# A change to a kernel

A Trainium2 kernel in raw Bass. Each change is traced through the code before it is run; then its result is given, and at the end why.

## The inputs

From the reference program:

~~~python
kernel_name = 'mk_audio_tower_d2_tok_audfeat768_r4_24239d'
~~~

The reference program's inputs, by name, type and shape:

~~~text
x: float32 [4, 64, 750]
L0_tok_w_t3: float32 [1, 4, 3]
L0_tok_b_t3: float32 [1]
L0_tok_w_c3: float32 [1, 4, 3]
L0_tok_b_c3: float32 [1]
L0_tok_w_t5: float32 [1, 4, 5]
L0_tok_b_t5: float32 [1]
L0_tok_w_c5: float32 [1, 4, 5]
L0_tok_b_c5: float32 [1]
L0_tok_w_t7: float32 [1, 4, 7]
L0_tok_b_t7: float32 [1]
L0_tok_w_c7: float32 [1, 4, 7]
L0_tok_b_c7: float32 [1]
L0_attn_Wq: float32 [192, 192]
L0_attn_Wk: float32 [192, 192]
L0_attn_Wv: float32 [192, 192]
L0_attn_Wo: float32 [192, 192]
L0_ffn_norm_w: float32 [192]
L0_ffn_router_w: float32 [8, 192]
L0_ffn_gate_w: float32 [8, 384, 192]
L0_ffn_up_w: float32 [8, 384, 192]
L0_ffn_down_w: float32 [8, 192, 384]
L1_attn_wq: float32 [192, 768]
L1_attn_wk: float32 [192, 768]
L1_attn_wv: float32 [192, 768]
L1_attn_wproj: float32 [768, 192]
L1_attn_bproj: float32 [192]
L1_attn_rk_v: float32 [30, 64]
L1_attn_rk_h: float32 [30, 64]
L1_attn_rv_v: float32 [30, 64]
L1_attn_rv_h: float32 [30, 64]
L1_ffn_Ws: float32 [192, 8]
L1_ffn_bs: float32 [8]
L1_ffn_W1: float32 [8, 192, 768]
L1_ffn_b1: float32 [8, 768]
L1_ffn_W2: float32 [8, 768, 192]
L1_ffn_b2: float32 [8, 192]
~~~

## The kernel

This version passes the check below. Parts that the changes do not touch are left out, as marked.

~~~python
import itertools
import numpy as np
import concourse.bass as bass
from concourse import mybir
from contextlib import ExitStack
F32 = mybir.dt.float32
F32R = mybir.dt.float32r
I32 = mybir.dt.int32
U32 = mybir.dt.uint32
ALU = mybir.AluOpType
ACT = mybir.ActivationFunctionType
AX = mybir.AxisListType
# ... lines 13 to 15 left out
CH, P = 6, 125
NT = B * CH
# ... lines 18 to 72 left out
        self.eng, self.sem, self.n = eng, sem, 0
# ... lines 74 to 88 left out
NE, SLOT = 8, 128
BEHIND = 5
BELOW = 23424
def token_mixer_and_attention(nc, keep, A, h, ident, W4, st, w1, wr, row):
    ctx = ExitStack()
    with ctx:
        def sb(name, shape, dt=F32):
            return ctx.enter_context(nc.sbuf_tensor(name, shape, dt))
        def sem(name):
            return keep.enter_context(nc.semaphore(name))
# ... lines 99 to 134 left out
        S = sb("S", [128, L])
# ... lines 136 to 172 left out
        s_w1, s_wh = [sem(f"s_w1_{e}") for e in range(NE)], sem("s_wh")
# ... lines 174 to 177 left out
        def _(sp):
# ... lines 179 to 197 left out
            def first_weights(e):
                sp.dma_start(w1[:, e, 1, :].bitcast(F32), A["m0_w1"][0:128, e]).then_inc(s_w1[e], 16)
                sp.dma_start(w1[0:64, e, 3, :].bitcast(F32), A["m0_w1"][128:E, e]).then_inc(s_w1[e], 16)
# ... lines 201 to 211 left out
        def _(pool):
# ... lines 213 to 235 left out
            for e in range(BEHIND, NE):
                pool.memset(w1[64:128, e, 3, :].bitcast(F32), 0.0)
            pool.memset(w4[64:128, :, 3, :].bitcast(F32), 0.0).then_inc(s_cst, 1)
            pool.wait_ge(s_cst, 2)
            for j in range(3):
                pool.wait_ge(s_w4hi, j + 1)
                pool.tensor_tensor(w4[:, j, 1, :], raw[:, j, 0, :], w4[:, j, 0, :].bitcast(F32), ALU.subtract
                                   ).then_inc(s_w4lo, 1)
                pool.wait_ge(s_w4lo, 2 * j + 1)
                pool.tensor_tensor(w4[0:64, j, 3, :], raw[0:64, j, 1, :], w4[0:64, j, 2, :].bitcast(F32), ALU.subtract
# ... lines 246 to 248 left out
            pool.tensor_tensor(diag[:], ident[0:D, 0:D].unsqueeze(1).broadcast_to([D, 12, D]),
                               rtc[:, 0, :].unsqueeze(2).broadcast_to([D, 12, D]), ALU.mult).then_inc(s_diag, 1)
# ... lines 251 to 253 left out
            for e in range(BEHIND):
                last = pool.memset(w1[64:128, e, 3, :].bitcast(F32), 0.0)
            last.then_inc(s_cst, 1)
            pool.wait_ge(s_cst, 3)
            for t in range(NT):
# ... lines 259 to 261 left out
                pool.tensor_tensor(hk, hk, hm[:, b, c, :].unsqueeze(2).broadcast_to([P, 3, D]), ALU.add
# ... lines 263 to 398 left out
        def _(act):
# ... lines 400 to 433 left out
            def round_weights(e):
                act.wait_ge(s_w1[e], 32)
                nc.scalar.activation(w1[:, e, 0, :], w1[:, e, 1, :].bitcast(F32), ACT.Copy)
                nc.scalar.activation(w1[64:128, e, 2, :], w1[0:64, e, 3, :].bitcast(F32), ACT.Copy)
                nc.scalar.activation(w1[0:64, e, 2, :], w1[0:64, e, 3, :].bitcast(F32), ACT.Copy).then_inc(s_wh, 1)
# ... lines 439 to 445 left out
            for e in range(BEHIND, NE):
                round_weights(e)
            act.wait_ge(s_basis, 1)
            for k in range(3):
                rows, slot = (slice(0, D), slice(D, 2 * D))[k % 2], k // 2
                last = nc.scalar.activation(vu[rows, slot].rearrange("d b i r -> d (b i) r"),
                                            basis[:, k, :, :].rearrange("d b i -> d (b i)").unsqueeze(2).broadcast_to(
# ... lines 453 to 463 left out
            round_weights(0)
            round_weights(1)
            for b in range(B):
# ... lines 467 to 474 left out
                if b < B - 1:
                    round_weights(b + 2)
# ... lines 477 to 483 left out
        def _(dve):
# ... lines 485 to 488 left out
            def rest_of_weights(e, part):
                dve.wait_ge(s_wh, (e - BEHIND) % NE + 1)
                if part == 0:
                    v.tensor_tensor(w1[:, e, 1, :], w1[:, e, 1, :].bitcast(F32), w1[:, e, 0, :].bitcast(F32),
                                    ALU.subtract)
                else:
                    v.tensor_tensor(w1[0:64, e, 3, :], w1[0:64, e, 3, :].bitcast(F32), w1[0:64, e, 2, :].bitcast(F32),
                                    ALU.subtract)
# ... lines 497 to 501 left out
            v.scalar_tensor_tensor(xc.rearrange("p c b d -> p (c b) d"),
                                   rs[:].rearrange("p b c -> p (b c)").unsqueeze(2).broadcast_to([P, NT, D]), -1.0 / D,
# ... lines 504 to 520 left out
            v.tensor_copy(statT[:, :, 1:4, 0:17], statT[:, :, 0:1, 0:17].broadcast_to([P, CH, 3, 17])).then_inc(s_rep, 1)
# ... lines 522 to 532 left out
            link(v.tensor_tensor(rtc[:, 0, :], rtc[:, 0, :], bm[0:D, 0, :], ALU.subtract))
            v.tensor_tensor(rtc[:, 1, :], rtc[:, 0, :], rtc[:, 0, :], ALU.mult).then_inc(s_usq, 1)
            link(v.tensor_copy(basis[:, :, :, 0], rtc[:, 0, :].rearrange("d (b k) -> d k b", k=3)))
            for k in range(3):
                rows, slot = (slice(0, D), slice(D, 2 * D))[k % 2], k // 2
                for a in range(3):
                    v.tensor_copy(qku[rows, 0, slot, :, 3 * a:3 * a + 3],
                                  basis[:, k, :, a:a + 1].broadcast_to([D, B, 3]))
# ... lines 541 to 543 left out
            for b in range(B):
                last = v.scalar_tensor_tensor(
                    hm[:, b], ps[1][0:P, 36 * (b // 2):36 * (b // 2) + 36].rearrange(
                        "p (c z k) -> p c z k", z=2, k=3)[:, :, b % 2, :], 0.5,
                    bm[0:P, 0, 3 * b:3 * b + 3].unsqueeze(1).broadcast_to([P, CH, 3]), ALU.mult, ALU.add)
# ... lines 549 to 554 left out
            link(v.tensor_tensor(ag, hg, mg.unsqueeze(2).broadcast_to([P, NT, 3]), ALU.subtract))
# ... lines 556 to 559 left out
            link(v.tensor_tensor(rs[:], rs[:], v0[0:P, :].unsqueeze(2).broadcast_to([P, B, CH]), ALU.add))
# ... lines 561 to 568 left out
            def product(out, n, a, src):
                link(v.tensor_tensor(pg[:, :, out:out + n], pg[:, :, 1 + a:2 + a].broadcast_to([P, NT, n]),
# ... lines 571 to 584 left out
            rest_of_weights(5, 0)
# ... lines 586 to 594 left out
            rest_of_weights(5, 1)
            for b in range(B):
# ... lines 597 to 600 left out
                for i in range(3):
                    last = v.tensor_tensor(T3[:, i, :].rearrange("r (h e) -> r h e", e=FEAT),
                                           T2[:, b, :].unsqueeze(2).broadcast_to([NR, H0, FEAT]),
                                           ps[(2, 3, 6)[i]][0:NR, 0:E].rearrange("r (h e) -> r h e", e=FEAT), ALU.mult)
                last.then_inc(s_T3, 1)
                rest_of_weights(one, 0)
                rest_of_weights(one, 1)
                if two is not None:
                    rest_of_weights(two, 0)
# ... lines 610 to 614 left out
                if two is not None:
                    rest_of_weights(two, 1)
# ... lines 617 to 623 left out
            for t in range(NT):
# ... lines 625 to 628 left out
                v.tensor_tensor(yn[:, t % 2, :].rearrange("p (h e) -> p h e", e=FEAT),
                                ps[t % 2][0:P, 0:E].rearrange("p (h e) -> p h e", e=FEAT),
                                rden[:, t % 2, :].unsqueeze(2).broadcast_to([P, H0, FEAT]), ALU.mult).then_inc(s_yn, 1)
                if t >= 2:
                    residual(t - 2)
                if t >= 4:
                    statistics(t - 4)
            residual(NT - 2)
            residual(NT - 1)
            for t in range(NT - 4, NT):
                statistics(t)
            dve.wait_ge(s_one, NT)
SLOT_BITS = SLOT.bit_length() - 1
BF16 = mybir.dt.bfloat16
RING = 4
GROUP = 4
SOON = 2
LOADED = 2
LANES = 12
PARTS = 3
FIRST = ((0, 0), (0, 1), (1, 0), (2, 2), (2, 3))
ROUNDED_FIRST = ((0, 0), (1, 0), (2, 2), (0, 1), (2, 3))
BHI, BLO = 64, 65
NTOK = NT * P
ROW_PARTS = (slice(0, 112), slice(112, P))
class Moe:
    def __init__(self, name, top, width, gated):
        self.name, self.top, self.width, self.gated = name, top, width, gated
        self.tiles = (NT * P * top - NE) // SLOT + NE
        self.turns = (self.tiles - 2) // RING
        self.rest = self.tiles - RING * self.turns
        assert 2 <= self.rest
        self.cols = 2 * width if gated else width
        self.kc = width // 128
        self.wide = E if gated else 2 * E
# ... lines 664 to 670 left out
def moe(nc, keep, A, h, ident, cfg, out, st=None, w1=None, wr=None, row=None, room=None, share=None, Y=None,
        s_back=None, mv=None, rstd=None, X=None):
    name, top, S, turns, rest = cfg.name, cfg.top, cfg.tiles, cfg.turns, cfg.rest
    ctx = ExitStack()
    with ctx:
        def sb(n, shape, dt=F32):
            return ctx.enter_context(nc.sbuf_tensor(f"{name}_{n}", shape, dt))
        def sem(n):
            return keep.enter_context(nc.semaphore(f"{name}_{n}"))
        if not cfg.gated:
            sb("w1_room", [128, NE, 4, cfg.cols], F32R)
            wr, row = sb("wr", [96, 2, 32]), sb("row", [P, NE])
        w2 = sb("w2", [128, NE, cfg.kc, E])
        b2 = None if cfg.gated else sb("b2", [128, NE, E])
        n = sb("n", [P, NT, E]) if cfg.gated else None
        with ExitStack() as late:
            lane1 = late.enter_context(nc.sbuf_tensor(f"{name}_lane1", [P, top, NT, SLOT], BF16))
            xg = late.enter_context(nc.sbuf_tensor(f"{name}_xg", [SLOT, RING, cfg.wide], F32))
            y = late.enter_context(nc.sbuf_tensor(f"{name}_y", [SLOT, RING, E], F32))
            hres = None if cfg.gated else late.enter_context(nc.sbuf_tensor(f"{name}_hres", [SLOT, RING, E], F32))
        xn = sb("xn", [P, NT, E])
        if not cfg.gated:
            n = xn
        posi = sb("posi", [P, 2, top, NT], I32)
        at = sb("at", [P, top, NT], BF16)
        lane = sb("lane", [P, top, NT], BF16)
        num_p = sb("num_p", [P, 1])
        num_2 = sb("num_2", [P, 1])
        num_t = sb("num_t", [P, NT], BF16)
        warm = sb("warm", [1, 1])
        iott = sb("iott", [P, S], BF16)
        iotl = sb("iotl", [P, SLOT], BF16)
        padrow = sb("padrow", [128, S])
        who = sb("who", [128, 3, S])
        take = sb("take", [128, RING * (turns + 2)], U32)
        give = sb("give", [128, S], U32)
        rows = sb("rows", [128, RING, 2], U32)
        known = st is not None
        if not known:
            st = sb("st", [P, NT, 6])
        if cfg.gated:
# ... lines 712 to 716 left out
        left = sb("left", [P, NT, NE]) if top == 2 else None
        tmp = sb("tmp", [P, NT, NE])
        oh = sb("oh", [P, top, NT, NE])
        msk = sb("msk", [P, NT, NE])
        pe_ = share if cfg.gated else sb("pe", [P, top, NT])
# ... lines 722 to 736 left out
        posf = sb("posf", [P, top, NT])
# ... lines 738 to 740 left out
        xB = None if cfg.gated else sb("xB", [128, 2, SLOT], F32R)
        part = None if cfg.gated else sb("part", [P, PARTS, NT], BF16)
        prob = None if cfg.gated else sb("prob", [128, S])
        tile0 = None if cfg.gated else sb("tile0", [P, top, NT, S], BF16)
        with ExitStack() as first:
            xnT = first.enter_context(nc.sbuf_tensor(f"{name}_xnT", [96, 2 * GROUP, 2, P], F32))
            lgT = first.enter_context(nc.sbuf_tensor(f"{name}_lgT", [128, NT // GROUP, P], F32))
            bias_hi, bias_lo = (None if cfg.gated else first.enter_context(
                nc.sbuf_tensor(f"{name}_bias_{x}", [NE, cfg.cols], F32R)) for x in ("hi", "lo"))
        with ExitStack() as early:
            def table(n, shape, dt):
                return early.enter_context(nc.sbuf_tensor(f"{name}_{n}", shape, dt))
            tile0 = table("tile0", [P, top, NT, S], BF16) if cfg.gated else tile0
            tile1 = table("tile1", [P, top, NT, 2, S], BF16)
        xT = sb("xT", [128, 2, 3, SLOT], F32R)
        act_g = sb("act_g", [SLOT, cfg.width]) if cfg.gated else None
        hid = sb("hid", [SLOT, cfg.width])
        with ExitStack() as early:
            tileP = None if cfg.gated else early.enter_context(
                nc.sbuf_tensor(f"{name}_tileP", [P, NT, PARTS, S], BF16))
# ... lines 761 to 763 left out
        if Y is None:
            Y = nc.dram_tensor(f"{name}_Y", (top * NTOK + (S + RING) * SLOT, E), F32, kind="Internal").ap()
        psX = ctx.enter_context(nc.psum_tensor(f"{name}_psX", [128, 512], F32))
        psG = [ctx.enter_context(nc.psum_tensor(f"{name}_psG{i}", [128, 2, 512], F32)) for i in range(2)]
        nH = cfg.width // 384
        psH = ctx.enter_context(nc.psum_tensor(f"{name}_psH", [128, nH, 512], F32))
        psY = ctx.enter_context(nc.psum_tensor(f"{name}_psY", [128, 512], F32))
        spare = ctx.enter_context(nc.psum_tensor(f"{name}_spare", [128, 512], F32)) if cfg.gated else psH[:, 1]
        s_in = [sem(f"in{j}") for j in range(RING)]
        s_st = [sem(f"st{j}") for j in range(RING)]
        s_w, s_r, s_z, s_X, s_cst = sem("w"), sem("r"), sem("z"), sem("X"), sem("cst")
        s_v, s_ln, s_sd, s_n = sem("v"), sem("ln"), sem("sd"), sem("n")
        s_xn, s_na, s_wt = (sem(k) if cfg.gated else None for k in ("xn", "na", "wt"))
        s_rt, s_rc, s_lg, s_ls, s_ex, s_m, s_rank, s_pos = (sem(k) for k in (
# ... lines 778 to 785 stand in the diff
            "xt", "xc", "gu", "sg", "h", "ht", "hc", "c", "y"))
        s_part, s_prob, s_b2, s_hr, s_wbr = (None if cfg.gated else sem(k) for k in ("part", "prob", "b2", "hr", "wbr"))
        stored = 16 * len(ROW_PARTS) * (B if cfg.gated else B + 1)
        block = ctx.enter_context(nc.Block())
        @block.sync
        def _(sp):
            if not cfg.gated:
                sp.dma_start(wr[:], A[f"{name}_wr"]).then_inc(s_r, 16)
                sp.dma_start(row[:], A[f"{name}_row"].partition_broadcast(P)).then_inc(s_r, 16)
                sp.dma_start(bias_lo[:].bitcast(F32), A[f"{name}_b1"]).then_inc(s_wb, 16)
                for e in range(LOADED, NE):
                    sp.dma_start(w1[:, e, 1, :].bitcast(F32), A[f"{name}_w1"][0:128, e]).then_inc(s_w1[e], 16)
                    sp.dma_start(w1[0:64, e, 3, :].bitcast(F32), A[f"{name}_w1"][128:E, e]).then_inc(s_w1[e], 16)
# ... lines 799 to 807 left out
            if not cfg.gated:
# ... lines 809 to 811 left out
                for row_, part in ((BHI, bias_hi), (BLO, bias_lo)):
                    sp.dma_start(w1[row_:row_ + 1, :, 3, :].bitcast(F32), part[:].bitcast(F32)).then_inc(s_wbr, 16)
# ... lines 814 to 821 left out
        def _(pool):
# ... lines 823 to 828 left out
            pool.iota(iot128[:], pattern=[[SLOT, NT]], base=0, channel_multiplier=0,
# ... lines 830 to 832 left out
            pool.iota(iotl[:], pattern=[[1, SLOT]], base=0, channel_multiplier=0,
                      allow_small_or_imprecise_dtypes=True)
            pool.iota(num_p[:], pattern=[[0, 1]], base=1, channel_multiplier=1, allow_small_or_imprecise_dtypes=True)
            pool.iota(num_2[:], pattern=[[0, 1]], base=1 + SLOT, channel_multiplier=1,
# ... lines 837 to 839 left out
            pool.iota(padrow[:], pattern=[[SLOT, S]], base=top * NTOK + 1, channel_multiplier=1,
# ... lines 841 to 850 left out
            for j in range(RING):
                row0 = top * NTOK + (S + j) * SLOT
                pool.dma_start(Y[row0:row0 + SLOT, :], zero[:]).then_inc(s_st[j], 16)
            keep.clear_old(pool)
            def gather(j, wanted):
                pool.indirect_dma_start(out=xg[:, j, :], out_offset=None, in_=X,
                                        in_offset=bass.IndirectOffsetOnAxis(ap=wanted, axis=0)
                                        ).then_inc(s_in[j], 16)
            def scatter(j):
                if out is None:
                    pool.indirect_dma_start(
                        out=Y, out_offset=bass.IndirectOffsetOnAxis(ap=rows[:, j, 1:2], axis=0),
                        in_=y[:, j, :], in_offset=None).then_inc(s_st[j], 16)
                else:
                    pool.indirect_dma_start(
# ... lines 866 to 872 stand in the diff
            pool.wait_ge(s_pos, 2)
            with pool.Fori(0, turns) as i:
                for j in range(RING):
                    if cfg.gated:
                        pool.wait_ge(s_xt, RING * i + (j + 1))
                    else:
                        pool.wait_ge(s_hr, RING * i + (j + 1))
                    pool.wait_ge(s_st[j], 16 * i + 16)
                    pool.tensor_copy(rows[:, j, 0:1], take[:, bass.ds(RING * i + (RING + j), 1)]).then_inc(s_col, 1)
                    pool.tensor_copy(rows[:, j, 1:2], give[:, bass.ds(RING * i + j, 1)]).then_inc(s_col, 1)
                    pool.wait_ge(s_col, 2 * RING * i + (2 * j + 2))
                    pool.sem_inc(s_turn, 1)
                    gather(j, rows[:, j, 0:1])
# ... lines 886 to 899 left out
        def _(pe):
# ... lines 901 to 937 left out
            logits_back(NT // GROUP - 2)
            logits_back(NT // GROUP - 1)
            keep_running(ahead_of["rank"])
            pe.wait_ge(s_m, 1)
            pe.wait_ge(s_cst, 1)
            mm = msk[:].rearrange("p t e -> p (t e)")
            nc.tensor.matmul(psG[0][0:P, 0, 0:NT * NE], tri[:], mm, start=True, stop=True)
            nc.tensor.matmul(psG[0][:, 1, 0:NT * NE], ones[0:P, 0:128], mm, start=True, stop=True).then_inc(s_rank, 1)
            keep_running(ahead_of["list"])
            pe.wait_ge(s_who, 1)
            for k in range(top):
                for t in range(NT):
# ... lines 950 to 956 stand in the diff
                                            tile1[:, k, t, :, :].rearrange("p n s -> p (n s)"),
                                            start=(k == 0 and t == 0), stop=(k == top - 1 and t == NT - 1))
            last.then_inc(s_rank, 1)
            def to_columns(buf):
                nc.tensor.transpose(psX[:, 0:SLOT], xg[:, buf, 0:128], ident[:])
                last = nc.tensor.transpose(psX[0:64, SLOT:2 * SLOT], xg[:, buf, 128:E], ident[:])
                last.then_inc(s_xt, 1)
            def first_products(buf, e, order=FIRST):
                half = cfg.cols // 2
# ... lines 966 to 972 stand in the diff
                        last = nc.tensor.matmul(psG[buf][:, g, 0:half], tokens,
                                                w1[0:rows_, bass.ds(e, 1), k, g * half:(g + 1) * half].rearrange(
                                                    "d o f -> d (o f)"),
                                                start=(x == 0), stop=(x == len(FIRST) - 1))
                    last.then_inc(s_gu, 1)
            def probabilities():
                pe.wait_ge(s_part, 1)
                for t in range(NT):
                    last = nc.tensor.matmul(psY[:, 256:256 + PARTS * S], lane1[:, 0, t, :],
                                            tileP[:, t, :, :].rearrange("p n s -> p (n s)"),
                                            start=(t == 0), stop=(t == NT - 1))
                last.then_inc(s_prob, 1)
            for j in range(2):
                keep_running(ahead_of["second" if j else "gather"])
                pe.wait_ge(s_in[j], 16)
                if j:
                    pe.wait_ge(s_xc, 1)
                to_columns(j)
            pe.wait_ge(s_xc, 1)
            pe.wait_ge(s_eid, 1)
            if cfg.gated:
# ... lines 994 to 1000 stand in the diff
            owner = [nc.tensor.alloc_register(f"{name}_owner{j}") for j in range(2)]
            nc.tensor.reg_load(owner[0], eid[0:1, 0:1])
            first_products(0, nc.tensor.snap(owner[0], min_val=0, max_val=NE - 1), FIRST if cfg.gated else ROUNDED_FIRST)
            if not cfg.gated:
                keep_running(ahead_of["shares"])
                probabilities()
                pe.wait_ge(s_w, 16 * (NE + 1))
            def turn(i, count, ahead):
                for j in range(count):
                    if j < ahead:
                        pe.wait_ge(s_in[(j + 2) % RING], 16 * i + 16 * (1 + (j + 2) // RING))
                        pe.wait_ge(s_xc, RING * i + (j + 2))
# ... lines 1013 to 1035 left out
        def _(act):
# ... lines 1037 to 1051 left out
            def round_weights(e):
                if e >= LOADED:
                    act.wait_ge(s_w1[e], 32)
                nc.scalar.activation(w1[:, e, 0, :], w1[:, e, 1, :].bitcast(F32), ACT.Copy)
                nc.scalar.activation(w1[64:128, e, 2, :], w1[0:64, e, 3, :].bitcast(F32), ACT.Copy)
                nc.scalar.activation(w1[0:64, e, 2, :], w1[0:64, e, 3, :].bitcast(F32), ACT.Copy).then_inc(s_wh, 1)
# ... lines 1058 to 1061 left out
                nc.scalar.activation(xnT[:, t % (2 * GROUP), :, :].rearrange("d k p -> d (k p)"),
                                     psG[t % 2][0:96, t // 2 % 2, 0:2 * P], ACT.Copy).then_inc(s_rc, 1)
            def logits_out(g):
                act.wait_ge(s_lt, g + 1)
                nc.scalar.activation(lgT[:, g, :], (psY, psX)[g % 2][:, 0:P], ACT.Copy).then_inc(s_lc, 1)
            for t in range(NT):
                turned(t)
                if t % GROUP == GROUP - 1 and t >= 2 * GROUP - 1:
                    logits_out(t // GROUP - 1)
                if cfg.gated:
                    if t % 2 and t + 5 < NT:
                        normalise(t + 5)
                else:
# ... lines 1075 to 1089 stand in the diff
            if not cfg.gated:
                for e in range(SOON + 1, NE):
                    round_weights(e)
            if cfg.gated:
                act.wait_ge(s_num, 1)
                for t in range(NT):
                    nc.scalar.activation(tile1[:, :, t, 1, :], tile0[:, :, t, :], ACT.Copy, scale=float(t)
                                         ).then_inc(s_wt, 1)
            def columns(buf):
                nc.scalar.activation(xT[:, buf, 0, :], psX[:, 0:SLOT], ACT.Copy)
                if not cfg.gated:
                    nc.scalar.activation(xB[0:64, buf, :], psX[0:64, SLOT:2 * SLOT], ACT.Copy)
                nc.scalar.activation(xT[0:64, buf, 2, :], psX[0:64, SLOT:2 * SLOT], ACT.Copy).then_inc(s_xh, 1)
# ... lines 1103 to 1111 left out
                    else:
                        act.wait_ge(s_gu, 2 * RING * i + (2 * j + 2))
                        act.wait_ge(s_ht, RING * i + (j + 1))
                        nc.scalar.activation(hid[:].rearrange("p (a f) -> p a f", a=2), psG[j % 2][:, :, 0:384],
                                             ACT.Gelu).then_inc(s_h, 1)
                    if j < ahead:
                        act.wait_ge(s_xt, RING * i + (j + 3))
                        columns(j % 2)
            with act.Fori(0, turns) as i:
                turn(i, RING, RING)
            turn(turns, rest, rest - 2)
        @block.vector
        def _(dve):
# ... lines 1125 to 1131 stand in the diff
                                       w1[0:64, e, 2, :].bitcast(F32), ALU.mult, ALU.subtract).then_inc(s_wl, 1)
            def rest_of_tokens(i, j):
                dve.wait_ge(s_xh, RING * i + (j + 1))
                v.tensor_tensor(xT[:, j % 2, 1, :], psX[:, 0:SLOT], xT[:, j % 2, 0, :].bitcast(F32), ALU.subtract)
                v.tensor_tensor(xT[64:128, j % 2, 2, :], psX[0:64, SLOT:2 * SLOT],
                                xT[0:64, j % 2, 2, :].bitcast(F32), ALU.subtract).then_inc(s_xc, 1)
                if not cfg.gated:
                    v.tensor_copy(hres[:, j % RING, :], xg[:, j % RING, E:2 * E]).then_inc(s_hr, 1)
            def normalise(t):
                v.tensor_scalar(n[:, t, :], h[:, t, :], mv[:, t, 0:1], rstd[:, t:t + 1], ALU.subtract,
                                ALU.mult).then_inc(s_n, 1)
            if cfg.gated:
                for t in range(NT):
# ... lines 1145 to 1166 left out
            else:
# ... lines 1168 to 1177 left out
                    v.tensor_scalar(rstd[:, b * CH:(b + 1) * CH], mv[:, b * CH:(b + 1) * CH, 1], EPS, None, ALU.add
                                    ).then_inc(s_ln, 1)
                for b in range(B):
                    if b == 1:
                        statistics(B - 1)
                    if b == 2:
                        spread(B - 1)
                    if b == B - 1:
                        dve.wait_ge(s_sd, 1)
                        link(v.reciprocal(rstd[:, b * CH:(b + 1) * CH], rstd[:, b * CH:(b + 1) * CH]))
                    for t in range(b * CH, (b + 1) * CH):
                        normalise(t)
                dve.wait_ge(s_wb, 17)
# ... lines 1191 to 1198 stand in the diff
            for bank, lo, hi in ((psH[0:P, 0], 0, 4 * GROUP), (psY[0:P], 4 * GROUP, NT)):
                lps = bank[:, 0:32 * (hi - lo)].rearrange("p (t x) -> p t x", x=32)[:, :, 0:NE]
                if cfg.gated:
                    link(v.tensor_copy(lg[:, lo:hi, :], lps))
                else:
                    link(v.tensor_tensor(lg[:, lo:hi, :], lps, row[:].unsqueeze(1).broadcast_to([P, hi - lo, NE]),
                                         ALU.add))
            link(v.tensor_reduce(lm[:], lg[:], AX.X, ALU.max))
            v.tensor_tensor(lg[:], lg[:], lm[:].unsqueeze(2).broadcast_to([P, NT, NE]), ALU.subtract).then_inc(s_ls, 1)
            dve.wait_ge(s_ex, 1)
            pr = lg
            dve.wait_ge(s_z, 2)
            for k in range(top):
                link(v.tensor_reduce(pe_[:, k, :], pr[:], AX.X, ALU.max))
                link(v.tensor_tensor(tmp[:], pr[:], pe_[:, k, :].unsqueeze(2).broadcast_to([P, NT, NE]), ALU.is_equal))
                link(v.scalar_tensor_tensor(tmp[:].rearrange("p t e -> p (t e)"), tmp[:].rearrange("p t e -> p (t e)"),
                                            -float(NE), iotx[:].rearrange("p t e -> p (t e)"), ALU.mult, ALU.add))
                link(v.tensor_reduce(idx[:], tmp[:], AX.X, ALU.min))
                link(v.tensor_tensor(oh[:, k, :, :], tmp[:], idx[:].unsqueeze(2).broadcast_to([P, NT, NE]),
                                     ALU.is_equal))
                if k + 1 < top:
                    link(v.scalar_tensor_tensor(left[:].rearrange("p t e -> p (t e)"),
                                                oh[:, k, :, :].rearrange("p t e -> p (t e)"), -2.0,
                                                lg[:].rearrange("p t e -> p (t e)"), ALU.mult, ALU.add))
                    pr = left
            if top == 2:
# ... lines 1225 to 1231 stand in the diff
            link(v.tensor_tensor_scan(inc[:].rearrange(flat), ones[:], tot[:].rearrange(flat), 0.0, ALU.mult, ALU.add))
            link(v.tensor_tensor(exc[:], inc[:], tot[:], ALU.subtract))
            link(v.tensor_tensor(cnt[:], inc[:, :, NT - 1], exc[:, :, 0], ALU.subtract))
            link(v.tensor_tensor(big[:], cnt[:].unsqueeze(2).broadcast_to([128, NE, NT]),
                                 iot128[:].unsqueeze(1).broadcast_to([128, NE, NT]), ALU.is_gt))
            link(v.tensor_reduce(nt_[:], big[:], AX.X, ALU.add))
            link(v.tensor_tensor_scan(cum[:], ones[:, 0:NE], nt_[:], 0.0, ALU.mult, ALU.add))
            link(v.tensor_tensor(cnt[:], cum[:], nt_[:], ALU.subtract))
            link(v.scalar_tensor_tensor(cnt[:], cnt[:], float(SLOT), exc[:, :, 0], ALU.mult, ALU.subtract))
            link(v.tensor_tensor(exc[:], exc[:], cnt[:].unsqueeze(2).broadcast_to([128, NE, NT]), ALU.add))
            link(v.tensor_tensor(pos, exc[0:P].rearrange("p e t -> p t e"),
                                 psG[0][0:P, 0, 0:NT * NE].rearrange("p (t e) -> p t e", e=NE), ALU.add))
            for k in range(top):
                link(v.tensor_tensor(tmp[:], pos, oh[:, k], ALU.mult))
                link(v.tensor_reduce(posf[:, k, :], tmp[:], AX.X, ALU.add))
            shape = [P, top * NT, S]
            link(v.tensor_copy(posi[:, 0], posf[:]))
# ... lines 1249 to 1255 stand in the diff
            dve.wait_ge(s_num, 1)
            for k in range(top):
                last = v.tensor_scalar(tile1[:, k, :, 0, :], tile0[:, k], (num_p, num_2)[k][:], None, ALU.mult)
            if cfg.gated:
                last.then_inc(s_who, 1)
            else:
# ... lines 1262 to 1269 stand in the diff
            def owners():
                link(v.tensor_tensor(ecmp[:], iots[:].unsqueeze(2).broadcast_to([1, S + 2, NE]),
                                     cum[0:1, :].unsqueeze(1).broadcast_to([1, S + 2, NE]), ALU.is_ge))
                link(v.tensor_reduce(eidf[:], ecmp[:], AX.X, ALU.add))
                link(v.tensor_scalar(eidf[:], eidf[:], float(NE - 1), None, ALU.min))
                v.tensor_copy(eid[:], eidf[:]).then_inc(s_eid, 1)
            if not cfg.gated:
                owners()
            dve.wait_ge(s_rank, 2)
            link(v.tensor_copy(who[:, 2, :], psY[:, 0:S]))
            if top == 2:
                link(v.tensor_scalar(who[:, 1, :], who[:, 2, :], float(SLOT), float(NTOK - SLOT), ALU.is_gt, ALU.mult))
                link(v.tensor_tensor(who[:, 2, :], who[:, 2, :], who[:, 1, :], ALU.add))
            link(v.scalar_tensor_tensor(who[:, 0, :], psY[:, S:2 * S], float(P), who[:, 2, :], ALU.mult, ALU.add))
            link(v.tensor_scalar(who[:, 1, :], who[:, 0, :], 0.0, None, ALU.is_equal))
            link(v.tensor_tensor(who[:, 2, :], who[:, 0, :], who[:, 1, :], ALU.add))
            if top == 2:
# ... lines 1287 to 1295 left out
            def divided():
                link(v.tensor_reduce(lm[:], lg[:], AX.X, ALU.add))
                link(v.reciprocal(lm[:], lm[:]))
                for k in range(top):
                    link(v.tensor_tensor(pe_[:, k, :], pe_[:, k, :], lm[:], ALU.mult))
            def normal_added(b):
                at_ = slice(b * CH, (b + 1) * CH)
                v.tensor_tensor(h[:, at_, :], h[:, at_, :], n[:, at_, :], ALU.add)
            if cfg.gated:
                owners()
                normal_added(0)
                normal_added(1)
                rest_of_tokens(0, 0)
                normal_added(2)
                rest_of_tokens(0, 1)
# ... lines 1311 to 1318 stand in the diff
                divided()
            if not cfg.gated:
                for x in range(PARTS):
                    link(v.tensor_copy(part[:, x, :], pe_[:, 0, :] if x == 0 else lm[:]))
                    if x + 1 < PARTS:
                        link(v.tensor_tensor(lm[:], pe_[:, 0, :] if x == 0 else lm[:], part[:, x, :], ALU.subtract))
                dve.wait_ge(s_wbr, 32)
                v.tensor_tensor(tileP[:], tile0[:, 0].unsqueeze(2).broadcast_to([P, NT, PARTS, S]),
                                part[:].rearrange("p x t -> p t x").unsqueeze(3).broadcast_to([P, NT, PARTS, S]),
                                ALU.mult).then_inc(s_part, 1)
            v.sem_inc(s_h, 1)
            v.sem_inc(s_hc, 1)
            v.sem_inc(s_y, 1)
# ... lines 1332 to 1424 left out
def relative_inputs(f):
# ... lines 1426 to 1460 left out
    out["bp"] = f["L1_attn_bproj"]
    return {"a1_" + k: v for k, v in out.items()}
class Room:
    def __init__(self, nc, sb):
# ... lines 1465 to 1468 left out
        bp = sb("bp", [P, E])
# ... lines 1470 to 1498 left out
        self.all = (wq, wkv, wp, rqv, rqh, rv, bp, qhi, qlo, khi, klo, work, pairs, outs, turning, vhi, vlo, hn, PT, Phi, Plo, nb, rdb, dcol, oh, ohT, st, rstd, mv_, mean, nmx, mrow, by_column)
def window_attention(nc, keep, A, h, ident, W4, room, share, Y0, s_back, mv1, rstd1, w11, X1):
    ctx = ExitStack()
    with ctx:
        def sem(n):
            return keep.enter_context(nc.semaphore(f"a1_{n}"))
        (wq, wkv, wp, rqv, rqh, rv, bp, qhi, qlo, khi, klo, work, pairs, outs, turning, vhi, vlo, hn, PT, Phi, Plo, nb, rdb, dcol, oh, ohT, st, rstd, mv_, mean, nmx, mrow, by_column) = room.all
# ... lines 1506 to 1509 left out
        s_bp = sem("bp")
# ... lines 1511 to 1568 left out
        def _(sp):
# ... lines 1570 to 1579 left out
            sp.dma_start(bp[:], A["a1_bp"].partition_broadcast(P)).then_inc(s_bpw, 16)
# ... lines 1581 to 1586 left out
            def turn(i, last_batch):
                wait = waiter(sp, i)
                for half in range(2):
# ... lines 1590 to 1613 left out
                    if half and last_batch:
# ... lines 1615 to 1618 left out
                        for e in range(LOADED):
# ... lines 1620 to 1647 left out
        def _(pool):
# ... lines 1649 to 1659 left out
            def queries_rest(i, half):
                wait = waiter(pool, i)
                for u in range(half * HG, half * HG + HG):
# ... lines 1663 to 1665 left out
                    pool.tensor_tensor(qlo[0:ONE, u % HG % QLO, :], work[0:ONE, u % HG, 0:L],
                                       qhi[0:ONE, u % HG, :].bitcast(F32), ALU.subtract
# ... lines 1668 to 2058 left out
        def _(act):
# ... lines 2060 to 2194 left out
            def turn(i, last_batch):
# ... lines 2196 to 2203 left out
                if last_batch:
# ... lines 2205 to 2208 left out
                    act.wait_ge(s_next, 32 * LOADED + 16 * len(ROW_PARTS) * (B - 1))
# ... lines 2210 to 2240 left out
        def _(dve):
# ... lines 2242 to 2274 left out
            def normalise(i, c):
                t = i * CH + c
                v.tensor_scalar(nb[:, c, :], h[:, bass.ds(t, 1), :].rearrange("p o e -> p (o e)"),
                                mean[:, bass.ds(t, 1)], rstd[:, bass.ds(t, 1)], ALU.subtract,
                                ALU.mult).then_inc(sg["tokens_normal"], 1)
            def split_tokens(i, g):
                waiter(dve, i)("columns_rounded", g + 1)
                at = slice(2 * g * P, 2 * (g + 1) * P)
                if g == 0:
                    v.tensor_tensor(hn[:, 1, L:L + 1], psM[:, 0, 0:1], hn[:, 0, L:L + 1].bitcast(F32), ALU.subtract)
                    v.tensor_tensor(hn[64:128, 2, L:L + 1], psM[0:64, 0, 2 * P:2 * P + 1],
                                    hn[0:64, 2, L:L + 1].bitcast(F32), ALU.subtract)
                v.tensor_tensor(hn[:, 1, at], psM[:, g % 2, 0:2 * P], hn[:, 0, at].bitcast(F32), ALU.subtract)
                v.tensor_tensor(hn[64:128, 2, at], psM[0:64, g % 2, 2 * P:4 * P], hn[0:64, 2, at].bitcast(F32),
                                ALU.subtract).then_inc(sg["columns_ready"], 1)
            def add_bias(i):
                waiter(dve, i)("tokens_normal", CH)
                hb = h[:, bass.ds(i * CH, CH), :]
                v.tensor_tensor(hb, hb, bp[:].unsqueeze(1).broadcast_to([P, CH, E]), ALU.add).then_inc(s_bp, 1)
            def keys_part(i, half, n):
                waiter(dve, i)("khi_ready", half * 6 + n + 1)
                pr, a = n // 2, n % 2
                for par in range(2):
                    to = slice(a * HALF, (a + 1) * HALF)
                    last = v.tensor_tensor(klo[0:64, 2 * pr + par, to], psM[64 * par:64 * par + 64, a, a:a + HALF],
                                           khi[0:64, 2 * pr + par, to].bitcast(F32), ALU.subtract)
# ... lines 2301 to 2342 left out
            def boundary(old, new):
                def values_rest(c):
# ... lines 2345 to 2348 left out
                    v.tensor_tensor(vlo[:, c, :, :],
                                    (psO, psS[1])[c > 1][0:P, c % 2, 0:HG * HD].rearrange("p (h d) -> p h d", d=HD),
                                    vhi[:, c, :, 0:64].bitcast(F32), ALU.subtract).then_inc(sg["vlo_ready"], 1)
# ... lines 2352 to 2360 left out
                def update(c):
# ... lines 2362 to 2365 left out
                    if c == 0:
                        dve.wait_ge(s_bp, i + 1)
# ... lines 2368 to 2410 left out
            def words(i, half, last_batch):
# ... lines 2412 to 2425 left out
                for x in range(HG * CH):
# ... lines 2427 to 2436 left out
                    v.tensor_tensor(Plo[:, wd % 2, :], PT[:, wd % 2, :], Phi[:, wd % 2, :].bitcast(F32),
                                    ALU.subtract).then_inc(sg["exp_rest"], 1)
# ... lines 2439 to 2456 left out
            def turn(i, last_batch):
# ... lines 2458 to 2464 left out
                if last_batch:
# ... lines 2466 to 2471 left out
                    v.scalar_tensor_tensor(w11[:, 0, 1, :], w11[:, 0, 1, :].bitcast(F32), 1.0,
                                           w11[:, 0, 0, :].bitcast(F32), ALU.mult, ALU.subtract)
                    v.scalar_tensor_tensor(w11[0:64, 0, 3, :], w11[0:64, 0, 3, :].bitcast(F32), 1.0,
                                           w11[0:64, 0, 2, :].bitcast(F32), ALU.mult, ALU.subtract)
# ... lines 2476 to 2521 left out
def build(nc, A, out):
    ctx = ExitStack()
    with ctx:
        h = ctx.enter_context(nc.sbuf_tensor("h", [P, NT, E], F32))
        ident = ctx.enter_context(nc.sbuf_tensor("ident", [128, 128], F32))
        late = ctx.enter_context(nc.sbuf_tensor("late", [P, 3 * NT], F32))
        share = late[:, 0:MOE0.top * NT].rearrange("p (k t) -> p k t", k=MOE0.top)
# ... lines 2529 to 2532 left out
        with ExitStack() as early:
            s_back = [ctx.enter_context(nc.semaphore(f"back{b}")) for b in range(B)]
            Y0 = nc.dram_tensor("m0_Y", (MOE0.top * NTOK + (MOE0.tiles + RING) * SLOT, E), F32, kind="Internal").ap()
# ... lines 2536 to 2540 left out
            with ExitStack() as top:
                below = top.enter_context(nc.sbuf_tensor("below", [128, BELOW], F32))
                w10 = top.enter_context(nc.sbuf_tensor("m0_w1", [128, NE, 4, MOE0.cols], F32R))
# ... lines 2544 to 2553 left out
        moe(nc, last, A, h, ident, MOE1, out, w1=w11, mv=mv1, rstd=rstd1, X=X1)
# ... lines 2555 to 2569 left out
~~~

## The check

Each version is built for the chip and then run in the instruction-level simulator with its race detector on. The run must end, and the outputs must be finite and agree with the reference within bounds. A version can fail by a data race, a semaphore race, a deadlock, NaN or inf, wrong values, a read of memory that it has not written, or a refusal by the build. The simulator fills memory that was never written with NaN and refuses most reads of bytes that still belong to an earlier tile. The race detector takes semaphore waits and drains, with what follows from them, as order. Queue order serves between TensorE's matmuls and transposes, except in the row-tile case below; on another engine it does not order a compute instruction's write after an earlier compute instruction's read, whatever the distance. It also counts as data races, when nothing orders them, two engines on one PSUM bank and 32-partition quadrant, reads included; two matmuls from different row tiles of one tiling mode into one bank and quadrant; and two Pool instructions in which different Q7 cores both read or both write the same 16 partitions, the cores being counted from each operand's start partition. A wait on an engine's compute instruction covers its earlier compute instructions. Most reads of SBUF or PSUM bytes last written under another tensor's name are refused, padding included.

## Change 1, to the kernel above

~~~diff
--- before.py
+++ after.py
@@ -778,8 +778,10 @@
             "rt", "rc", "lg", "ls", "ex", "m", "rank", "pos"))
         s_eid, s_num, s_b, s_who = sem("eid"), sem("num"), sem("b"), sem("who")
         s_lt, s_lc = sem("lt"), sem("lc")
+        s_lane, s_bp = sem("lane"), sem("bp")
         s_col, s_turn = sem("col"), sem("turn")
         s_w1 = {} if cfg.gated else {e: sem(f"w1_{e}") for e in range(LOADED, NE)}
+        s_wph, s_wpl = (None if cfg.gated else sem(k) for k in ("wph", "wpl"))
         s_wb, s_wh, s_wl, s_xo = (None if cfg.gated else sem(k) for k in ("wb", "wh", "wl", "xo"))
         s_xh = sem("xh")
         s_xt, s_xc, s_gu, s_sg, s_h, s_ht, s_hc, s_c, s_y = (sem(k) for k in (
@@ -866,7 +868,35 @@
                         out=out.rearrange("b l e -> (b l) e"),
                         out_offset=bass.IndirectOffsetOnAxis(ap=rows[:, j, 1:2], axis=0),
                         in_=y[:, j, :], in_offset=None, bounds_check=NTOK - 1, oob_is_err=False).then_inc(s_st[j], 16)
+            def round_weights(e):
+                if e >= LOADED:
+                    pool.wait_ge(s_w1[e], 32)
+                pool.tensor_copy(w1[:, e, 0, :], w1[:, e, 1, :].bitcast(F32))
+                pool.tensor_copy(w1[64:128, e, 2, :], w1[0:64, e, 3, :].bitcast(F32))
+                pool.tensor_copy(w1[0:64, e, 2, :], w1[0:64, e, 3, :].bitcast(F32)).then_inc(s_wph, 1)
+            def rest_of_weights(e):
+                if e <= SOON:
+                    pool.wait_ge(s_wph, e)
+                else:
+                    pool.wait_ge(s_wh, e + 1 - SOON)
+                pool.tensor_tensor(w1[:, e, 1, :], w1[:, e, 1, :].bitcast(F32), w1[:, e, 0, :].bitcast(F32),
+                                   ALU.subtract)
+                pool.tensor_tensor(w1[0:64, e, 3, :], w1[0:64, e, 3, :].bitcast(F32), w1[0:64, e, 2, :].bitcast(F32),
+                                   ALU.subtract).then_inc(s_wpl, 1)
+            if not cfg.gated:
+                for e in range(1, SOON + 1):
+                    round_weights(e)
+                    rest_of_weights(e)
+                rest_of_weights(SOON + 1)
             pool.wait_ge(s_X, stored)
+            if not cfg.gated:
+                pool.wait_ge(s_lane, 1)
+                for k in range(top):
+                    pool.tensor_tensor(lane1[:, k, LANES:NT], iotl[:].unsqueeze(1).broadcast_to([P, LANES, SLOT]),
+                                       lane[:, k, LANES:NT].unsqueeze(2).broadcast_to([P, LANES, SLOT]), ALU.is_equal
+                                       ).then_inc(s_bp, 1)
+            if not cfg.gated:
+                rest_of_weights(SOON + 2)
             pool.wait_ge(s_pos, 1)
             for j in range(RING):
                 gather(j, take[:, j:j + 1])
@@ -950,7 +980,10 @@
                     if t % LANES == 0:
                         if k or t:
                             keep_running(ahead_of["sums"])
-                        pe.wait_ge(s_b, (k * NT + t) // LANES + 1)
+                        if not cfg.gated:
+                            pe.wait_ge(s_bp if t else s_b, k + 1)
+                        else:
+                            pe.wait_ge(s_b, (k * NT + t) // LANES + 1)
                     if k == 0 and cfg.gated:
                         pe.wait_ge(s_wt, t + 1)
                     last = nc.tensor.matmul(psY[:, 0:2 * S], lane1[:, k, t, :],
@@ -966,7 +999,8 @@
                 for g in range(2):
                     for x, (m, k) in enumerate(order):
                         if order is ROUNDED_FIRST and k == 1 and g == 0:
-                            pe.wait_ge(s_wl, NE)
+                            pe.wait_ge(s_wl, NE - SOON - 2)
+                            pe.wait_ge(s_wpl, SOON + 2)
                         tokens, rows_ = xT[:, buf, m, :], 128
                         if k == 3 and not cfg.gated:
                             tokens, rows_ = xB[0:BLO + 1, buf, :], BLO + 1
@@ -994,7 +1028,8 @@
                 pe.wait_ge(s_w, 16 * NE)
             else:
                 pe.wait_ge(s_wbr, 32)
-                pe.wait_ge(s_wh, NE)
+                pe.wait_ge(s_wh, NE - SOON)
+                pe.wait_ge(s_wph, SOON)
                 pe.wait_ge(s_xo, 1)
             pe.sem_inc(s_ht, 1)
             pe.sem_inc(s_c, 1)
@@ -1075,15 +1110,11 @@
                     if t == CH - 1:
                         act.wait_ge(s_wb, 16)
                         nc.scalar.activation(bias_hi[:], bias_lo[:].bitcast(F32), ACT.Copy).then_inc(s_wb, 1)
-                    if t % CH == CH - 1 and 0 < t // CH < SOON:
-                        round_weights(t // CH)
                     if t == CH - 1:
                         roots(B - 1)
                         act.sem_inc(s_wh, 1)
                         nc.scalar.activation(warm[:], ident[0:1, 0:1], ACT.Exp)
             logits_out(NT // GROUP - 1)
-            if not cfg.gated:
-                round_weights(SOON)
             act.wait_ge(s_ls, 1)
             nc.scalar.activation(lg[:], lg[:], ACT.Exp).then_inc(s_ex, 1)
             nc.scalar.activation(warm[:], ident[0:1, 0:1], ACT.Silu if cfg.gated else ACT.Gelu)
@@ -1125,7 +1156,7 @@
             v = nc.vector
             link = Chain(dve, s_v)
             def rest_of_weights(e):
-                dve.wait_ge(s_wh, e + 1)
+                dve.wait_ge(s_wh, e + 1 - SOON)
                 v.scalar_tensor_tensor(w1[:, e, 1, :], w1[:, e, 1, :].bitcast(F32), 1.0, w1[:, e, 0, :].bitcast(F32),
                                        ALU.mult, ALU.subtract)
                 v.scalar_tensor_tensor(w1[0:64, e, 3, :], w1[0:64, e, 3, :].bitcast(F32), 1.0,
@@ -1191,8 +1222,6 @@
                 v.tensor_tensor(bias_lo[:], bias_lo[:].bitcast(F32), bias_hi[:].bitcast(F32), ALU.subtract
                                 ).then_inc(s_wb, 1)
                 v.sem_inc(s_wl, 1)
-                for e in range(1, SOON):
-                    rest_of_weights(e)
             dve.wait_ge(s_lg, NT // GROUP)
             if not cfg.gated:
                 dve.wait_ge(s_r, 32)
@@ -1225,7 +1254,6 @@
                 v.tensor_tensor(msk[:], oh[:, 0], oh[:, 1], ALU.add).then_inc(s_m, 1)
             else:
                 v.tensor_copy(msk[:], oh[:, 0]).then_inc(s_m, 1)
-                rest_of_weights(SOON)
             dve.wait_ge(s_rank, 1)
             flat = "p e t -> p (e t)"
             link(v.tensor_copy(tot[:], psG[0][:, 1, 0:NT * NE].rearrange("p (t e) -> p e t", e=NE)))
@@ -1249,7 +1277,7 @@
             link(v.tensor_scalar(posi[:, 1], posi[:, 0], SLOT_BITS, None, ALU.logical_shift_right))
             link(v.tensor_scalar(posi[:, 0], posi[:, 0], SLOT - 1, None, ALU.bitwise_and))
             link(v.tensor_copy(at[:], posi[:, 1]))
-            link(v.tensor_copy(lane[:], posi[:, 0]))
+            v.tensor_copy(lane[:], posi[:, 0]).then_inc(s_lane, 1)
             v.tensor_tensor(tile0[:].rearrange("p k t s -> p (k t) s"),
                             at[:].rearrange("p k t -> p (k t)").unsqueeze(2).broadcast_to(shape),
                             iott[:].unsqueeze(1).broadcast_to(shape), ALU.is_equal).then_inc(s_num, 1)
@@ -1262,8 +1290,9 @@
                 v.tensor_tensor(tile1[:, 0, :, 1, :], tile0[:, 0], num_t[:].unsqueeze(2).broadcast_to([P, NT, S]),
                                 ALU.mult).then_inc(s_who, 1)
             dve.wait_ge(s_X, stored)
+            dve.wait_ge(s_lane, 1)
             for k in range(top):
-                for t in range(0, NT, LANES):
+                for t in range(0, LANES if not cfg.gated else NT, LANES):
                     v.tensor_tensor(lane1[:, k, t:t + LANES], iotl[:].unsqueeze(1).broadcast_to([P, LANES, SLOT]),
                                     lane[:, k, t:t + LANES].unsqueeze(2).broadcast_to([P, LANES, SLOT]), ALU.is_equal
                                     ).then_inc(s_b, 1)
@@ -1311,8 +1340,8 @@
                 divided()
                 normal_added(3)
             else:
-                for e in range(SOON + 1, NE):
-                    if e == NE - 2:
+                for e in range(SOON + 3, NE):
+                    if e == NE - 1:
                         rest_of_tokens(0, 0)
                     rest_of_weights(e)
                 rest_of_tokens(0, 1)
~~~

### Trace

1. The hunks, in order.
- Semaphores: adds `s_lane`, `s_bp`, `s_wph`, `s_wpl`.
- Pool: adds `round_weights(e)` for e = 1, 2 and `rest_of_weights(e)` for e = 1 to 4 (planes 0 to 3 of `w1`), plus `lane1[:, k, 12:24]` with `s_bp`.
- PE sums: waits on `s_bp` for t = 12 and on `s_b` for t = 0.
- PE `ROUNDED_FIRST`: `s_wl >= 4` and `s_wpl >= 4` in place of `s_wl >= 8`.
- PE before the first products: `s_wh >= 6` and `s_wph >= 2`.
- ACT: drops rounding of e = 1 and 2.
- DVE: shifts the `s_wh` threshold by SOON, drops the remainders of e = 1 and e = 2, signals `s_lane`, writes half of `lane1`, and finishes experts 5 to 7 only.

2. Counts on `s_wh`. ACT now gives 1 by `act.sem_inc(s_wh, 1)`, then one each for e = 3, 4, 5, 6, 7, total 6. PE asks `NE - SOON` = 6. For e = 3 the Pool asks 3 + 1 - 2 = 2, which is the value after ACT's e = 3. For e = 4 it asks 3. DVE asks 4, 5, 6 for e = 5, 6, 7. Each threshold matches the producer, since one queue makes all the increments in order.

3. Counts on the others. `s_wl`: one `v.sem_inc`, then e = 5, 6, 7, total 4; PE asks 8 - 2 - 2 = 4. `s_wpl`: e = 1, 2, 3, 4, total 4; PE asks 4. `s_wph`: e = 1 and 2, total 2; PE asks 2. Expert 0 was finished in the attention block on `w11[:, 0, ...]`. No expert is skipped or done twice.

4. Can the Pool's early wait close a cycle? `rest_of_weights(3)` needs ACT's e = 3, which comes after `act.wait_ge(s_ls, 1)`. DVE reaches `s_ls` through the logits, whose printed waits (`s_lg`, `s_r`) name no increment from the new Pool section. The Pool then waits for `s_X` and `s_lane`; DVE gives `s_lane` after `s_rank >= 1`, with no printed need of `s_bp` or `s_wpl`. PE's second rank step needs `s_bp`, which the Pool gives before `rest_of_weights(4)`. That one needs ACT's e = 4, which waits for nothing printed beyond its load. No cycle appears.

5. Pool `round_weights(1)`, operand by operand. The operands are SBUF only, so the bar on PSUM for the Pool is not touched. The three instructions are:
`pool.tensor_copy(w1[:, e, 0, :], w1[:, e, 1, :].bitcast(F32))`
`pool.tensor_copy(w1[64:128, e, 2, :], w1[0:64, e, 3, :].bitcast(F32))`
`pool.tensor_copy(w1[0:64, e, 2, :], w1[0:64, e, 3, :].bitcast(F32)).then_inc(s_wph, 1)`
No wait stands between them. Which cores do the writing? With cores counted from each operand's start partition, the first output starts at 0: core 4 writes partitions 64 to 79, core 5 writes 80 to 95, core 6 writes 96 to 111, core 7 writes 112 to 127. The second output starts at 64: core 0 writes 64 to 79, core 1 writes 80 to 95, core 2 writes 96 to 111, core 3 writes 112 to 127. So in the same 16 partitions two different cores write, in back-to-back instructions.

6. Does something order them? The GPSIMD engine reference of the Trainium skill says that consecutive Pool instructions are no barrier between the Q7 cores: a core starts the next instruction when its own share is done. The first copy carries no `then_inc` at all, so nothing can wait for it before the second. The only increment is on the third copy, and `pool.wait_ge(s_wph, e)` comes after all three.

7. Does the difference in bytes save it? Plane 0 and plane 2 are disjoint, so no value is spoiled. The check, however, is worded by 16-partition group: different cores both writing the same 16 partitions is counted as a data race. Under that wording the pair of step 5 meets it. The reads of copies 1 and 2 both start at 0, so the same cores read partitions 0 to 63, and the reads add nothing. The third copy writes 0 to 63 with cores 0 to 3, as the first does, and does not clash.

8. The same form elsewhere on the Pool: `w1[64:128, e, 3, :]` memsets in the token mixer also start at 64, and there `last.then_inc(s_cst, 1)` and `pool.wait_ge(s_cst, 3)` stand before the following start-0 operands. The new code has no such wait. The trip e = 2 repeats the pair: its first copy follows `rest_of_weights(1)`, whose two outputs start at 0, so that boundary is clean, but its own second copy clashes again.

9. Pool `rest_of_weights`. For e = 1 the wait `s_wph >= 1` covers the rounding by the third copy's increment. In-place subtraction reads planes 1 and 0 and writes plane 1, all from partition 0; the second works on 0:64. The cores agree. The last preceding reads of plane 1 and plane 3 are the rounding copies, covered by the wait, or by ACT's increment for e = 3 and 4.

10. Loads. Expert 1 is below LOADED = 2, so there is no `s_w1` wait; its load was awaited in the attention block by `s_next`. Expert 2 waits for `s_w1[2] >= 32`, its two DMAs. The bias rows go to `w1[64:66, :, 3, :]`, disjoint from rows 0:64 read here.

11. `lane1`. `lane` is written by DVE with `s_lane`, and the Pool waits for it. `iotl` is the Pool's own, starting at partition 0, the same cores. `range(0, LANES)` on DVE makes one trip, slots 0 to 11, so `s_b` = 1 for top 1; the Pool writes 12 to 23. With k = 0, PE at t = 12 asks `s_bp >= 1`, and at t = 0 `s_b >= 1`. The Pool's `s_X >= stored` stands before its write over the `xn` bytes, as on DVE, and `s_lane` follows the logits. The first link of `lane` is replaced by `dve.wait_ge(s_lane, 1)` ahead of DVE's own read. This part holds on the printed lines.

12. Weighing. The counts, the waits on loads and the split of `lane1` are consistent. The fault sits at the first trip of the Pool's `round_weights(1)`: cores 4 to 7 and then cores 0 to 3 write partitions 64 to 127 with no semaphore between. It does not depend on the schedule, since nothing in the code orders the two, and it is met before the other new sections. The values would agree, so the forecast is a data race reported between the first two rounding copies on the Pool.

Verdict before the run: it fails with a data race (chance of passing: 12 in 100).

### Result

The version was refused by the build.

~~~text
AssertionError: tensor_tensor on nc.gpsimd: is_equal with in0 dt.bfloat16, in1 dt.bfloat16 and out dt.bfloat16 has no Pool-engine datapath: with a floating-point out the Pool engine runs only pow, or add, subtract and mult on floating-point inputs (neuron-cc: NCC_IBIR766 "the Pool engine only supports pow/add/subtract/mult for float TensorTensor", or NCC_IXCG966 / NCC_IXCG083 when in0 is a 32- or 64-bit integer); use nc.vector.tensor_tensor
  line 2596, in kernel: build(nc, A, out)
  line 2583, in build: moe(nc, last, A, h, ident, MOE1, out, w1=w11, mv=mv1, rstd=rstd1, X=X1)
  line 823, in moe: @block.gpsimd
  line 895, in _: pool.tensor_tensor(lane1[:, k, LANES:NT], iotl[:].unsqueeze(1).broadcast_to([P, LANES, SLOT]),
~~~

## Trying a fix

The message refuses the Pool's `pool.tensor_tensor(lane1[:, k, LANES:NT], ..., ALU.is_equal`: inputs and output are BF16, and with a floating-point output the Pool has only pow, add, subtract and mult. The change set this off by moving slots 12 to 23 from DVE; step 11 passed it. A repair must make the comparison elsewhere. The Pool can keep the broadcast difference: `iotl` and `lane` are integers 0 to 127, so it is exact in BF16 and zero exactly at equality. DVE then compares it with 0.0 in place, after `s_bp`, and PE waits for that through `s_b`. The hidden clash of steps 5 to 8 is mended too: the first rounding copy signals `s_wph`, the Pool waits before the output at partition 64, and the counts double.

~~~diff
--- before.py
+++ after.py
@@ -872,10 +872,11 @@
                 if e >= LOADED:
                     pool.wait_ge(s_w1[e], 32)
-                pool.tensor_copy(w1[:, e, 0, :], w1[:, e, 1, :].bitcast(F32))
+                pool.tensor_copy(w1[:, e, 0, :], w1[:, e, 1, :].bitcast(F32)).then_inc(s_wph, 1)
+                pool.wait_ge(s_wph, 2 * e - 1)
                 pool.tensor_copy(w1[64:128, e, 2, :], w1[0:64, e, 3, :].bitcast(F32))
                 pool.tensor_copy(w1[0:64, e, 2, :], w1[0:64, e, 3, :].bitcast(F32)).then_inc(s_wph, 1)
             def rest_of_weights(e):
                 if e <= SOON:
-                    pool.wait_ge(s_wph, e)
+                    pool.wait_ge(s_wph, 2 * e)
                 else:
                     pool.wait_ge(s_wh, e + 1 - SOON)
@@ -894,5 +895,5 @@
                 for k in range(top):
                     pool.tensor_tensor(lane1[:, k, LANES:NT], iotl[:].unsqueeze(1).broadcast_to([P, LANES, SLOT]),
-                                       lane[:, k, LANES:NT].unsqueeze(2).broadcast_to([P, LANES, SLOT]), ALU.is_equal
+                                       lane[:, k, LANES:NT].unsqueeze(2).broadcast_to([P, LANES, SLOT]), ALU.subtract
                                        ).then_inc(s_bp, 1)
             if not cfg.gated:
@@ -981,8 +982,5 @@
                         if k or t:
                             keep_running(ahead_of["sums"])
-                        if not cfg.gated:
-                            pe.wait_ge(s_bp if t else s_b, k + 1)
-                        else:
-                            pe.wait_ge(s_b, (k * NT + t) // LANES + 1)
+                        pe.wait_ge(s_b, (k * NT + t) // LANES + 1)
                     if k == 0 and cfg.gated:
                         pe.wait_ge(s_wt, t + 1)
@@ -1030,5 +1028,5 @@
                 pe.wait_ge(s_wbr, 32)
                 pe.wait_ge(s_wh, NE - SOON)
-                pe.wait_ge(s_wph, SOON)
+                pe.wait_ge(s_wph, 2 * SOON)
                 pe.wait_ge(s_xo, 1)
             pe.sem_inc(s_ht, 1)
@@ -1304,4 +1302,8 @@
                 v.tensor_copy(eid[:], eidf[:]).then_inc(s_eid, 1)
             if not cfg.gated:
+                for k in range(top):
+                    dve.wait_ge(s_bp, k + 1)
+                    v.tensor_scalar(lane1[:, k, LANES:NT], lane1[:, k, LANES:NT], 0.0, None, ALU.is_equal
+                                    ).then_inc(s_b, 1)
                 owners()
             dve.wait_ge(s_rank, 2)
~~~

Subtract is an operation the message allows, and DVE's comparison restores the same zeros and ones. `s_b` reaches 2 and PE asks 1, then 2; `s_wph` reaches 4 with waits at 1, 2, 3 and 4. DVE's new wait closes no printed cycle, because `s_lane` is given before it. The main risk is a left-out Pool instruction before the first rounding copy that starts at another partition, or a left-out wait on the old counts. Chance of passing: 70 in 100.

The patched version passed the check.

The run confirms that the build accepts the patched version and that the check passes; it was not run on a chip. The refusal is cured. No run tested the `s_wph` waits alone. "A repair must make the comparison elsewhere" is too strong: the message states its limit for a Pool `tensor_tensor` with a floating-point output. The reason given for the absence of a cycle is incomplete: before `s_bp` the Pool also waits for `s_wh` at 2 and for `s_X`. ACT gives the former after `s_ls`, and DVE has given `s_ls` and passed its own wait on `s_X` before its new wait. Given up: DVE again compares all 24 slots and waits for the Pool before `owners()`, and PE no longer waits on `s_bp`. For slots 12 to 23 the Pool's subtraction is now an added instruction and takes no comparison from DVE, while the rounding of experts 1 and 2 and the remainders of experts 1 to 4 stay on the Pool.

## Why change 1 failed

The deciding rule comes from the message: it limits what a Pool `tensor_tensor` with a floating-point output may run, and equality is outside that list. Before the change the same comparison stood on DVE for both halves of `lane1`, where the build takes it. The assertion is raised while the Pool block of `MOE1` is traced, so the simulator and its race detector never start.

On a chip. The build refuses this version, so no program exists and nothing reaches a chip.

The trace in hindsight. Step 11 went wrong. It checked who writes `lane` and `iotl`, the trip counts and the thresholds, then closed with "This part holds on the printed lines". It never asked whether `ALU.is_equal` is legal in a Pool `tensor_tensor` on BF16. On what the Pool may run, step 5 checked only that the rounding operands lie in SBUF. The printed code gave a hint: the Pool's printed `tensor_tensor` calls before the change use `ALU.subtract`, `ALU.mult` and `ALU.add`, while the printed `is_equal` ones stand on DVE.

Step 12 also put the race first, though a refusal by the build comes before any run. The race of steps 5 to 7 was not reached, so no run confirms it. It rests on the check's wording and on the Q7 cores being counted from each operand's start partition. The patched version does not have it: the first rounding copy increments `s_wph`, and the Pool waits for `2 * e - 1` before the copy whose output starts at partition 64.

To carry over. When an elementwise operation moves from DVE to the Pool, check the instruction form and ALU operation together against the operand dtypes before counting semaphores: here `tensor_tensor` with `is_equal` and a floating-point output was refused, while `tensor_tensor` with `subtract` on the same operands was accepted.
